# A change to a kernel

A Trainium2 kernel in raw Bass. Each change is traced through the code before it is run; then its result is given, and at the end why.

## The inputs

From the reference program:

~~~python
kernel_name = 'mk_early_fusion_d2_tok_img512_r4_581f2e'
~~~

The reference program's inputs, by name, type and shape:

~~~text
x: float32 [32, 3, 112, 112]
txt: float32 [32, 77, 128]
L0_tok_W_patch: float32 [768, 128]
L0_tok_b_patch: float32 [128]
L0_tok_pos_embed: float32 [1, 49, 128]
L0_tok_W_coord: float32 [128, 8]
L0_tok_b_coord: float32 [8]
L0_tok_W_spinor: float32 [128, 4]
L0_tok_b_spinor: float32 [4]
L0_tok_W_embed: float32 [8, 128]
L0_tok_b_embed: float32 [128]
L0_tok_ln_gamma: float32 [128]
L0_tok_ln_beta: float32 [128]
L0_tok_W_out: float32 [128, 128]
L0_tok_b_out: float32 [128]
L0_attn_W_dq: float32 [128, 64]
L0_attn_W_uq: float32 [64, 128]
L0_attn_W_qr: float32 [64, 16]
L0_attn_W_dkv: float32 [128, 85]
L0_attn_W_ukv: float32 [85, 256]
L0_attn_W_kr: float32 [128, 16]
L0_attn_W_o: float32 [128, 128]
L0_attn_q_ln_g: float32 [64]
L0_attn_q_ln_b: float32 [64]
L0_attn_kv_ln_g: float32 [85]
L0_attn_kv_ln_b: float32 [85]
L0_ffn_expert_sel: float32 [32, 128]
L0_ffn_keys: float32 [32, 128, 128]
L0_ffn_values: float32 [32, 128, 128]
L1_attn_w_qkv: float32 [384, 128]
L1_attn_w_agg: float32 [128, 128]
L1_attn_b_agg: float32 [128]
L1_ffn_Wq: float32 [1024, 128]
L1_ffn_bq: float32 [1024]
L1_ffn_keys: float32 [8, 2, 128, 64]
L1_ffn_w_down_embed: float32 [16384, 128]
L1_ffn_w_up_embed: float32 [16384, 128]
~~~

## The kernel

This version passes the check below. Parts that the changes do not touch are left out, as marked.

~~~python
import math
from contextlib import ExitStack
import concourse.bass as bass
import numpy as np
from concourse import mybir
F32 = mybir.dt.float32
BF16 = mybir.dt.bfloat16
U32 = mybir.dt.uint32
I32 = mybir.dt.int32
ALU = mybir.AluOpType
ACT = mybir.ActivationFunctionType
AXX = mybir.AxisListType.X
B, D = 32, 128
PAIRS = B // 2
IMG, PATCH, CH = 112, 16, 3
SIDE = IMG // PATCH
NTOK = SIDE * SIDE
NTXT = 77
S = NTOK + NTXT
KCH = CH * PATCH * PATCH // 128
DC, DS = 8, 4
# ... lines 22 to 32 left out
QUARTERS = 2 * KPT // QK
HK = QK // 2
LANES, HALFTOK = 128, S // 2
# ... lines 36 to 44 stand in the diff
RSQRT_MAGIC = float(0x5F1FFFF9)
RSQRT_STEPS = [(0.703952253, 0.703952253 * 2.38924456), (0.5 * (1 + 3.2e-7), 1.5 * (1 + 3.2e-7))]
# ... lines 47 to 81 stand in the diff
        a_v b_hnT2 b_q a_expsa b_k a_expsb a_pTa a_pTb b_v b_expsa b_expsb b_pTa b_pTb b_oT a_oT
        b_hnT3 b_qha b_qhb b_softmax
# ... lines 84 to 95 stand in the diff
            "w_q": (RQ, 256), "w_k": (RKV, 256), "w_kr": (128, 256), "w_v": (RKV, D), "w_o": (128, D),
            "rope_q": (128, S), "rope_k": (128, S), "mask": (S, S)},
    "moe": {"sel": (128, E0), "iota": (S, E0), "keys": (128, E0 * H0), "values": (128, E0 * D)},
    "at1": {"w_q": (128, 256), "w_k": (128, 256), "w_v": (128, D), "w_o": (128, D), "b_o": (1, D)},
    "pk": {"w_q": (128, PH * 128), "b_q": (128, PH), "keys": (128, PH * NE), "iota": (S, TOPK),
           "lane": (S, LANES), "nth": (S, GCOLS)},
}
def columns(pack):
    at, out = 0, {}
# ... lines 105 to 109 left out
    def __init__(self, sem, per, credit=0):
        self.sem, self.per, self.credit = sem, per, credit
    def at(self, pair, n):
        return pair * self.per + (n + self.credit)
class Chain:
    def __init__(self, steps, pair, start=0, end=None):
        self.steps, self.pair, self.n, self.sem = steps, pair, start, steps.sem
        self.last = steps.per if end is None else end
    def after(self, n):
        self.n += n
        assert self.n <= self.steps.per
        return self.steps.at(self.pair, self.n)
# ... lines 122 to 125 left out
def fusion_program(nc, patches, txt, packs, rows, out):
    ctx = ExitStack()
    with ctx:
        def sb(name, shape, dt=F32):
            return ctx.enter_context(nc.sbuf_tensor("s_" + name, shape, dt))
        def signal(name, per, credit=0):
            return Signal(ctx.enter_context(nc.semaphore(name)), per, credit)
        where, packed = {}, {}
# ... lines 134 to 138 left out
        def W(pack, name):
            return where[pack, name]
        ident = W("tok", "ident")
        posb = sb("posb", [128, NTOK])
        ident16 = sb("ident16", [S, S], BF16)
        mask16 = sb("mask16", [S, S], BF16)
# ... lines 145 to 177 left out
        selidx = sb("selidx", [S, 2, 8], U32)
# ... lines 179 to 184 left out
        i8 = sb("i8", [S, 2, PH, 2, TOPK], U32)
        sums = sb("sums", [S, PH, TOPK, TOPK])
        best = sb("best", [S, 2 * PH, TOPK])
        bpos = sb("bpos", [S, 2 * PH, TOPK], U32)
        place = [sb(f"place{n}", [S, 2 * PH, TOPK], U32) for n in range(2)]
# ... lines 190 to 193 left out
        tail = sb("tail", [S, 2, GCOLS])
        ez = sb("ez", [S, 2 * PH, TOPK])
        esum = sb("esum", [S, 2 * PH, 1])
# ... lines 197 to 202 stand in the diff
        hcur = sb("hcur", [S, 2, D])
        xd, ga, gb, gu, gt, gv, val = (sb(n, [S, 2, QK]) for n in ("xd", "ga", "gb", "gu", "gt", "gv", "val"))
        yT = sb("yT", [128, 2, S])
# ... lines 206 to 212 stand in the diff
            return moved_rows[:, k // (QUARTERS // 2), :]
        HID_BANKS, QH_BANKS = (2, 5), (5, 2, 3, 5)
        def bank(n, rows_, width):
# ... lines 216 to 221 stand in the diff
        txt_in = signal("txt_in", 16)
        xT_mm = signal("xT_mm", 1)
        xT_sb = signal("xT_sb", 1)
# ... lines 225 to 265 left out
        idx_ready = [signal(f"idx_ready{n}", 1) for n in range(2)]
        idxf_sb = signal("idxf_sb", 2)
        idx_mm = signal("idx_mm", 2)
# ... lines 269 to 275 left out
        yT_sb = signal("yT_sb", 2, credit=2)
        y_mm = signal("y_mm", 2, credit=2)
        y_sb = signal("y_sb", 2, credit=2)
# ... lines 279 to 294 left out
        def _(pool):
            with pool.Fori(0, PAIRS) as pair:
                for k in range(NQ):
                    if k % HQ == 0:
                        pool.wait_ge(idx_ready[k // HQ].sem, idx_ready[k // HQ].at(pair, 1))
                        pool.sem_inc(passed_pool, 1)
                    pool.wait_ge(up_mm.sem, up_mm.at(pair, k - SLOTS + 1))
                    pool.sem_inc(passed_pool, 1)
                    pool.wait_ge(moved[k % SLOTS].sem, moved[k % SLOTS].at(pair, 2 * 16 * (k // SLOTS)))
                    pool.sem_inc(passed_pool, 1)
# ... lines 305 to 311 left out
        def _(sp):
            def load_patches(pair):
                sp.wait_ge(xT_mm.sem, xT_mm.at(pair, 0))
                sp.dma_start(pT[:, :, :].rearrange("p c t -> p (c t)"),
                             patches[bass.ds(pair, 1), :, :].rearrange("a p n -> p (a n)")
                             ).then_inc(patches_in.sem, 16)
            def load_txt(pair):
                sp.wait_ge(h1_sb.sem, h1_sb.at(pair, 0))
                sp.dma_start(h0[NTOK:S, :, :],
                             txt[bass.ds(pair * 2, 2), :, :].rearrange("j s d -> s j d")
                             ).then_inc(txt_in.sem, 16)
            def move(pair, k):
                j, n, at = k // HQ, gathers_of(k), (k % HQ) * QK
                if k % HQ == 0:
                    sp.wait_ge(up_mm.sem, up_mm.at(pair - 1, (j + 1) * HQ))
                    sp.sem_inc(passed_sp, 1)
                sp.wait_ge(gathered[k % SLOTS].sem, gathered[k % SLOTS].at(pair, 16 * n * (k // SLOTS + 1)))
                for half in range(2):
                    sp.dma_start(moved_rows[half * HALFTOK + at:half * HALFTOK + at + n, j, :],
                                 ring[S + half:S + half + 1, k % SLOTS, 0:n, :]
                                 ).then_inc(moved[k % SLOTS].sem, 16)
            def store(pair, j):
                sp.wait_ge(y_sb.sem, y_sb.at(pair, j + 1))
                sp.dma_start(out[bass.ds(pair * 2 + j, 1), :, :].rearrange("a s d -> s (a d)"),
# ... lines 336 to 349 left out
                move(pair, HQ + 3)
            sp.sem_inc(stored[0].sem, 16)
# ... lines 352 to 360 stand in the diff
            sp.dma_start(packed["pk"][:, :], packs["pk"]).then_inc(loaded["pk"].sem, 16)
            for pair in (1, 2):
# ... lines 363 to 365 left out
            with sp.Fori(4, PAIRS) as ahead:
# ... lines 367 to 370 left out
            for j in range(2):
                sp.wait_ge(stored[j].sem, stored[j].at(PAIRS - 1, 16))
        @block.tensor
        def _(pe):
            def mm(out_, lhsT, rhs, start=True, stop=True):
                return pe.matmul(out_, lhsT, rhs, start=start, stop=stop)
            def transposes(src, b, rows_=S):
                for j in range(2):
                    last = pe.transpose(ps[0:src.shape[2], b, j * rows_:(j + 1) * rows_], src[:, j, :],
                                        ident[0:rows_, 0:rows_])
# ... lines 381 to 394 stand in the diff
                last.then_inc(cs_mm.sem, 1)
            def a_ck(pair):
                pe.wait_ge(ck_sb.sem, ck_sb.at(pair, 1))
                pe.sem_inc(passed_pe, 1)
                transposes(ck, 4, NTOK).then_inc(ckT_mm.sem, 1)
            def a_enh(pair):
                pe.wait_ge(ckT_sb.sem, ckT_sb.at(pair, 1))
                for j in range(2):
                    o_ = ps[0:NTOK, 4, j * D:(j + 1) * D]
                    mm(o_, xT[:, j, :], ident, True, False)
                    last = mm(o_, ckT[:, j, :], W("tok", "w_emb"), False, True)
                last.then_inc(xenh_mm.sem, 1)
            def a_xnT(pair):
                pe.wait_ge(xn_sb.sem, xn_sb.at(pair, 1))
                pe.sem_inc(passed_pe, 1)
                transposes(xn, 4, NTOK).then_inc(xnT_mm.sem, 1)
            def a_h0(pair):
                pe.wait_ge(xnT_sb.sem, xnT_sb.at(pair, 1))
                for j in range(2):
                    o_ = ps[0:NTOK, 4, j * D:(j + 1) * D]
                    mm(o_, xnT[:, j, :], W("tok", "w_out"), True, False)
                    last = mm(o_, W("tok", "ones")[:, 0:NTOK], W("tok", "b_out"), False, True)
                last.then_inc(h0_mm.sem, 1)
            def a_hnT(pair):
                pe.wait_ge(hnA_sb.sem, hnA_sb.at(pair, 1))
                transposes(hnA, 4).then_inc(hnTA_mm.sem, 1)
            def a_down(pair):
                if isinstance(pair, int):
                    pe.wait_ge(loaded["at0"].sem, 16)
                pe.wait_ge(hnTA_sb.sem, hnTA_sb.at(pair, 1))
                for j in range(2):
                    last = mm(ps[0:S, 4, j * 149:(j + 1) * 149], hnTA[:, j, :], W("at0", "w_down"))
                last.then_inc(down_mm.sem, 1)
            def a_cT(pair):
                pe.wait_ge(cn_sb.sem, cn_sb.at(pair, 1))
                pe.sem_inc(passed_pe, 1)
                for j in range(2):
                    pe.transpose(ps[0:RQ, 4, j * S:(j + 1) * S], cn[:, j, 0:RQ], ident[0:S, 0:S])
                    last = pe.transpose(ps[0:RKV, 4, (2 + j) * S:(3 + j) * S], cn[:, j, RQ:RQ + RKV],
                                        ident[0:S, 0:S])
                last.then_inc(cT_mm.sem, 1)
            def a_q(pair):
                pe.wait_ge(cT_sb.sem, cT_sb.at(pair, 1))
                for g in range(2):
                    last = mm(ps[:, 4, g * 2 * S:(g + 1) * 2 * S], W("at0", "w_q")[:, g * 128:(g + 1) * 128],
                              cqT[:, :, :])
                last.then_inc(qkv_mm[0].sem, 1)
            def a_k(pair):
                pe.wait_ge(qk_sb[0].sem, qk_sb[0].at(pair, 1))
                for g in range(2):
                    o_ = ps[:, 4, g * 2 * S:(g + 1) * 2 * S]
                    mm(o_, W("at0", "w_k")[:, g * 128:(g + 1) * 128], ckvT[:, :, :], True, False)
                    last = mm(o_, W("at0", "w_kr")[:, g * 128:(g + 1) * 128], hnTA[:, :, :], False, True)
                last.then_inc(qkv_mm[0].sem, 1)
            def a_v(pair):
                pe.wait_ge(qk_sb[0].sem, qk_sb[0].at(pair, 2))
                for j in range(2):
                    last = mm(ps[0:S, 4, j * D:(j + 1) * D], ckvT[:, j, :], W("at0", "w_v"))
                last.then_inc(qkv_mm[0].sem, 1)
            def head_scores(n, part):
                for c in (2 * part, 2 * part + 1):
                    j, g = SLOT_OF[c]
                    for b in range(4):
                        r = HROWS * b
                        last = mm(ps[0:S, b, c * S:(c + 1) * S], qT[r:r + HROWS, g, j, :],
# ... lines 460 to 465 stand in the diff
                for b in range(4):
                    mm(ps[0:S, b, 0:HB * S].rearrange("p (h s) -> p h s", h=HB), ident16[:, :],
                       mask16[:, :].unsqueeze(1).broadcast_to([S, HB, S]), True, False)
# ... lines 469 to 476 left out
            def prob_transposes(pair, n, part):
                for b in (2 * part, 2 * part + 1):
                    pe.wait_ge(exp_sb[n].sem, exp_sb[n].at(pair, b + 1))
                    for h in range(HB):
                        last = pe.transpose(ps[0:S, b, h * S:(h + 1) * S], prob[:, b * HB + h, :],
# ... lines 482 to 487 stand in the diff
                    for c, (j, g) in enumerate(SLOT_OF):
                        h = j * HEADS + g * HB + b
                        last = mm(ps[0:S, to, h * (DH + 1):(h + 1) * (DH + 1)], probT[:, b * HB + c, :],
# ... lines 491 to 496 left out
            def output_projection(pair, n, to):
                pe.wait_ge(oT_sb[n].sem, oT_sb[n].at(pair, 1))
                for j in range(2):
                    o_ = ps[0:S, to, j * D:(j + 1) * D]
                    last = mm(o_, oT[n][:, j, :], W(f"at{n}", "w_o"), True, n == 0)
                    if n == 1:
                        last = mm(o_, W("tok", "ones")[:, 0:S], W("at1", "b_o"), False, True)
# ... lines 504 to 507 left out
            def b_logits(pair):
                if isinstance(pair, int):
                    pe.wait_ge(loaded["moe"].sem, 16)
                pe.wait_ge(hnTB_sb.sem, hnTB_sb.at(pair, 1))
                for j in range(2):
                    last = mm(ps[0:S, 5, j * E0:(j + 1) * E0], hnTB[:, j, :], W("moe", "sel"))
                last.then_inc(logit_mm.sem, 1)
            def moe(n):
                def step(pair):
                    if n < STEPS:
# ... lines 518 to 521 left out
                        for q in range(EG):
                            e = n * EG + q
                            last = mm(ps[:, HID_BANKS[n % 2], q * 2 * S:(q + 1) * 2 * S],
# ... lines 525 to 539 left out
            def b_q(pair):
                if isinstance(pair, int):
                    pe.wait_ge(loaded["at1"].sem, 16)
# ... lines 543 to 547 left out
            def b_k(pair):
# ... lines 549 to 553 left out
            def b_v(pair):
# ... lines 555 to 558 left out
            def b_qh(pair, part):
                if isinstance(pair, int):
                    pe.wait_ge(loaded["pk"].sem, 16)
# ... lines 562 to 584 left out
            def spread(j):
                def lanes(pair):
                    pe.wait_ge(idxf_sb.sem, idxf_sb.at(pair, j + 1))
                    mm(idx_ps[:, j, :], ident[0:S, :], idxf[:, j, 0:GCOLS], True, False)
                    mm(idx_ps[:, j, :], W("pk", "lane"), tail[:, j, :], False, True).then_inc(idx_mm.sem, 1)
                return lanes
            def e_up(k, part):
                def up(pair):
                    j = k // HQ
                    pe.wait_ge(scaled_sb.sem, scaled_sb.at(pair, 2 * k + part + 1))
                    if k % HQ == 0 and part == 0:
                        pe.wait_ge(yT_sb.sem, yT_sb.at(pair, j - 1))
                    for r in range(part * HK, (part + 1) * HK):
                        last = pe.matmul(ps[0:D, 7, j * S:(j + 1) * S], row_of(k, r)[:, D:2 * D],
                                         ident[0:S, 0:S], start=k % HQ == 0 and r == 0,
# ... lines 600 to 603 left out
            def e_back(j):
                def back(pair):
                    pe.wait_ge(yT_sb.sem, yT_sb.at(pair, j + 1))
                    pe.wait_ge(y_sb.sem, y_sb.at(pair, j))
                    pe.transpose(ps[0:S, 6, 2 * D:3 * D], yT[:, j, :], ident).then_inc(y_mm.sem, 1)
                return back
            def pieces(with_a):
                return {
                    "a_x": a_x, "a_cs": a_cs, "a_ck": a_ck, "a_enh": a_enh, "a_xnT": a_xnT, "a_h0": a_h0,
                    "a_hnT": a_hnT, "a_down": a_down, "a_cT": a_cT, "a_q": a_q, "a_k": a_k, "a_v": a_v,
                    "a_scoresa": a_scores_a, "a_scoresb": lambda p: scores_b(p, 0),
                    "a_pTa": lambda p: prob_transposes(p, 0, 0), "a_pTb": lambda p: prob_transposes(p, 0, 1),
                    "a_pva": lambda p: weighted_values(p, 0, 4, 0), "a_pvb": lambda p: weighted_values(p, 0, 4, 1),
                    "a_oT": lambda p: output_transposes(p, 0, 4), "a_out": lambda p: output_projection(p, 0, 4),
                    "b_hnT1": lambda p: b_hnT(p, 1, 5), "b_hnT2": lambda p: b_hnT(p, 2, 5),
                    "b_hnT3": lambda p: b_hnT(p, 3, 5), "b_logits": b_logits,
                    "b_q": b_q, "b_k": b_k, "b_v": b_v,
                    "b_scoresa": lambda p: b_scores_a(p, with_a), "b_scoresb": lambda p: scores_b(p, 1),
                    "b_pTa": lambda p: prob_transposes(p, 1, 0), "b_pTb": lambda p: prob_transposes(p, 1, 1),
                    "b_pva": lambda p: weighted_values(p, 1, 5, 0), "b_pvb": lambda p: weighted_values(p, 1, 5, 1),
                    "b_oT": lambda p: output_transposes(p, 1, 5), "b_out": lambda p: output_projection(p, 1, 5),
                    "b_qha": lambda p: b_qh(p, 0), "b_qhb": lambda p: b_qh(p, 1),
                    "b_keys0a": b_keys(0), "b_keys1a": b_keys(1),
# ... lines 627 to 637 stand in the diff
            with pe.Fori(1, PAIRS - 2) as pair:
                run(SCHEDULE["pe"], pieces(True), z=pair - 1, e=pair, b=pair + 1, a=pair + 2)
            run(SCHEDULE["pe"], pieces(False), z=PAIRS - 3, e=PAIRS - 2, b=PAIRS - 1)
# ... lines 641 to 643 left out
        def _(act):
            def copy(out_, in_, scale=1.0):
                return act.activation(out_, in_, ACT.Copy, scale=scale)
            def flat(t):
                return t.rearrange("p j s -> p (j s)")
            def a_ck(pair):
                act.wait_ge(ckT_mm.sem, ckT_mm.at(pair, 1))
                copy(flat(ckT[:, :, :]), bank(4, DC + 1, 2 * NTOK)).then_inc(ckT_sb.sem, 1)
            def a_xnT(pair):
                act.wait_ge(xnT_mm.sem, xnT_mm.at(pair, 1))
                act.activation(flat(xnT[:, :, :]), bank(4, 128, 2 * NTOK), ACT.Identity,
                               scale=W("tok", "ln_g"), bias=W("tok", "ln_b")).then_inc(xnT_sb.sem, 1)
            def a_hnT(pair):
# ... lines 657 to 662 stand in the diff
                act.activation(flat(ckvT[:, :, :]), ps[0:RKV, 4, 2 * S:4 * S], ACT.Identity,
                               scale=W("at0", "kv_g"), bias=W("at0", "kv_b")).then_inc(cT_sb.sem, 1)
            def values(pair, n, from_):
                act.wait_ge(qkv_mm[n].sem, qkv_mm[n].at(pair, 3))
                copy(vA[n][:, :, 0:DH], bank(from_, S, 2 * D).rearrange("p (h d) -> p h d", d=DH)
                     ).then_inc(v_sb[n].sem, 1)
            def exps(pair, n, part):
                act.wait_ge(nmx_sb[n].sem, nmx_sb[n].at(pair, part + 1))
                for g in range(part * HEADS, (part + 1) * HEADS):
                    last = act.activation(prob[:, g, :], ps[0:S, g // HB, (g % HB) * S:(g % HB + 1) * S],
# ... lines 673 to 675 left out
            def prob_transposes(pair, n, part, with_a=False):
                if with_a:
                    act.wait_ge(pv_mm[0].sem, pv_mm[0].at(pair + 1, 1))
                if n == 0 and (not isinstance(pair, int) or pair >= 2):
                    act.wait_ge(rows_sb.sem, rows_sb.at(pair - 2, 1))
                for b in (2 * part, 2 * part + 1):
                    act.wait_ge(probT_mm[n].sem, probT_mm[n].at(pair, b + 1))
                    copy(flat(probT[:, b * HB:(b + 1) * HB, :]), bank(b, S, HB * S)).then_inc(probT_sb[n].sem, 1)
            def output_transposes(pair, n, from_):
                act.wait_ge(oT_mm[n].sem, oT_mm[n].at(pair, 1))
                copy(flat(oT[n][:, :, :]), bank(from_, 128, 2 * S)).then_inc(oT_sb[n].sem, 1)
            def b_hnT(pair, n, from_):
                act.wait_ge(hnTB_mm.sem, hnTB_mm.at(pair, n))
                copy(flat(hnTB[:, :, :]), bank(from_, 128, 2 * S)).then_inc(hnTB_sb.sem, 1)
            def b_logits(pair):
                act.wait_ge(logit_mm.sem, logit_mm.at(pair, 1))
                act.activation(flat(el[:, :, :]), bank(5, S, 2 * E0), ACT.Exp, scale=-1.0).then_inc(el_sb.sem, 1)
            def moe(n):
                def step(pair):
# ... lines 695 to 697 left out
                    act.activation(hidT[:, n % 2, :, :, :].rearrange("p e j s -> p (e j s)"),
                                   bank(HID_BANKS[n % 2], 128, EG * 2 * S), ACT.Relu).then_inc(hid_sb.sem, 1)
                return step
            def b_q(pair, with_a):
# ... lines 702 to 706 left out
            def b_k(pair):
# ... lines 708 to 710 left out
            def b_qh(pair, part):
                if isinstance(pair, int):
                    act.wait_ge(loaded["pk"].sem, 16)
# ... lines 714 to 737 left out
            def e_back(j):
                def back(pair):
                    act.wait_ge(up_mm.sem, up_mm.at(pair, (j + 1) * HQ))
                    act.wait_ge(y_mm.sem, y_mm.at(pair - 1, j + 1))
                    copy(yT[:, j, :], ps[0:D, 7, j * S:(j + 1) * S]).then_inc(yT_sb.sem, 1)
                return back
            def pieces(with_a):
                return {
                    "a_ck": a_ck, "a_xnT": a_xnT, "a_hnT": a_hnT, "a_cT": a_cT, "a_v": lambda p: values(p, 0, 4),
                    "a_expsa": lambda p: exps(p, 0, 0), "a_expsb": lambda p: exps(p, 0, 1),
                    "a_pTa": lambda p: prob_transposes(p, 0, 0), "a_pTb": lambda p: prob_transposes(p, 0, 1),
                    "a_oT": lambda p: output_transposes(p, 0, 4),
                    "b_hnT1": lambda p: b_hnT(p, 1, 5), "b_hnT2": lambda p: b_hnT(p, 2, 5),
                    "b_hnT3": lambda p: b_hnT(p, 3, 5), "b_logits": b_logits,
                    "b_q": lambda p: b_q(p, with_a), "b_k": b_k, "b_v": lambda p: values(p, 1, 5),
                    "b_expsa": lambda p: exps(p, 1, 0), "b_expsb": lambda p: exps(p, 1, 1),
                    "b_pTa": lambda p: prob_transposes(p, 1, 0, with_a),
                    "b_pTb": lambda p: prob_transposes(p, 1, 1, with_a),
                    "b_oT": lambda p: output_transposes(p, 1, 5),
                    "b_qha": lambda p: b_qh(p, 0), "b_qhb": lambda p: b_qh(p, 1), "b_softmax": lambda p: key_exps(p, 0),
                    "x_softmax": lambda p: key_exps(p, 1),
                    **{f"m{n}": moe(n) for n in range(STEPS)},
                    **{f"{ez_of(k)}_dots{k}b": e_dots(k) for k in range(NQ)},
                    **{f"{ez_of(k)}_values{k}{x}": e_values(k, part)
# ... lines 762 to 772 stand in the diff
            with act.Fori(1, PAIRS - 2) as pair:
                run(SCHEDULE["act"], pieces(True), z=pair - 1, e=pair, b=pair + 1, a=pair + 2)
# ... lines 775 to 778 left out
        def _(dve):
            def norm(c, t, srcs, dsts, done):
# ... lines 781 to 784 left out
                dve.sem_inc(passed_dve, 1)
# ... lines 786 to 807 left out
            def a_x(c, pair):
# ... lines 809 to 812 left out
            def a_cs(c, pair):
# ... lines 814 to 818 left out
                dve.tensor_tensor(sq[:, :, :], cs[:, :, DC:], cs[:, :, DC:], ALU.mult).then_inc(c.sem, 1)
                dve.wait_ge(c.sem, c.after(1))
                dve.tensor_reduce(ck[:, :, DC:DC + 1], sq[:, :, :], AXX, ALU.add).then_inc(c.sem, 1)
# ... lines 822 to 824 left out
            def a_enh(c, pair):
# ... lines 826 to 828 left out
            def a_h0(c, pair):
# ... lines 830 to 835 left out
            def a_down(c, pair):
# ... lines 837 to 863 left out
            def a_out(c, pair):
# ... lines 865 to 867 left out
            def b_norm1(c, pair):
                dve.wait_ge(h1_sb.sem, h1_sb.at(pair, 1))
                norm_pair(c, 1, h1, hnB, hnB_sb)
            def b_router(c, pair):
# ... lines 872 to 876 left out
                dve.sem_inc(passed_dve, 1)
# ... lines 878 to 880 left out
                dve.sem_inc(passed_dve, 1)
# ... lines 882 to 893 left out
            def moe(n):
                def step(c, pair):
# ... lines 896 to 908 left out
                    dve.sem_inc(moe_sb.sem, 1)
                return step
            def b_norm2(c, pair):
                norm_pair(c, 1, h1, hnB, hnB_sb)
            def b_out(c, pair):
# ... lines 914 to 921 left out
            def b_keys(j):
                def top(c, pair):
                    for m in range(2):
                        dve.wait_ge(sub_mm.sem, sub_mm.at(pair, j * 2 + m + 1))
                        dve.sem_inc(passed_dve, 1)
# ... lines 927 to 930 left out
            def b_places(j):
                def places(c, pair):
                    dve.wait_ge(c.sem, c.after(0))
                    dve.sem_inc(passed_dve, 1)
# ... lines 935 to 939 left out
            def b_best(j):
                def best_sums(c, pair):
                    grid = [S, PH, TOPK, TOPK]
                    dve.tensor_tensor(sums[:, :, :, :], s8[:, j, :, 0, :].unsqueeze(3).broadcast_to(grid),
                                      s8[:, j, :, 1, :].unsqueeze(2).broadcast_to(grid), ALU.add
                                      ).then_inc(c.sem, 1)
                    dve.wait_ge(c.sem, c.after(1))
                    dve.sem_inc(passed_dve, 1)
                    for h in range(PH):
                        dve.max(best[:, j * PH + h, :], sums[:, h, :, :].rearrange("p a b -> p (a b)")
                                ).then_inc(c.sem, 1)
                    dve.wait_ge(c.sem, c.after(PH))
                    dve.sem_inc(passed_dve, 1)
                    for h in range(PH):
                        dve.max_index(bpos[:, j * PH + h, :], best[:, j * PH + h, :],
                                      sums[:, h, :, :].rearrange("p a b -> p (a b)")).then_inc(c.sem, 1)
                    dve.wait_ge(c.sem, c.after(PH))
                return best_sums
            def b_rows(j):
                def best_rows(c, pair):
                    hs = slice(j * PH, (j + 1) * PH)
                    grid = [S, PH, TOPK, TOPK]
                    dve.tensor_scalar(place[0][:, hs, :], bpos[:, hs, :], 3, None, ALU.logical_shift_right
                                      ).then_inc(c.sem, 1)
                    dve.tensor_scalar(place[1][:, hs, :], bpos[:, hs, :], 7, None, ALU.bitwise_and
                                      ).then_inc(c.sem, 1)
                    dve.wait_ge(sub_read.sem, sub_read.at(pair, 2 * j + 2))
                    for t in range(2):
                        dve.wait_ge(c.sem, c.after(1))
                        dve.tensor_tensor(onehot[t], place[t][:, hs, :].unsqueeze(3).broadcast_to(grid),
                                          W("pk", "iota").unsqueeze(1).unsqueeze(1).broadcast_to(grid),
                                          ALU.is_equal).then_inc(c.sem, 1)
                    for t in range(2):
                        dve.wait_ge(c.sem, c.after(1))
                        dve.tensor_tensor(onehot[t], onehot[t], i8[:, j, :, t, :].unsqueeze(2).broadcast_to(grid),
                                          ALU.mult).then_inc(c.sem, 1)
                    for t in range(2):
                        dve.wait_ge(c.sem, c.after(1))
                        dve.tensor_reduce(picked[t][:, :, :], onehot[t], AXX, ALU.add).then_inc(c.sem, 1)
                    dve.wait_ge(c.sem, c.after(2))
                    dve.scalar_tensor_tensor(idxf[:, j, :], picked[0][:, :, :].rearrange("p h k -> p (h k)"),
                                             float(NE), picked[1][:, :, :].rearrange("p h k -> p (h k)"),
                                             ALU.mult, ALU.add).then_inc(c.sem, 1)
                    dve.wait_ge(c.sem, c.after(1))
                    if j == 1:
                        dve.sem_inc(rows_sb.sem, 1)
                    dve.tensor_scalar(tail[:, j, :], W("pk", "nth"), idxf[:, j, GCOLS:KPT], None, ALU.mult
                                      ).then_inc(idxf_sb.sem, 1)
                return best_rows
            def softmax(c, pair, j, weights):
# ... lines 990 to 993 left out
                if j == 1 and (not isinstance(pair, int) or pair > 0):
# ... lines 995 to 1000 left out
                                  esum[:, hs, :].broadcast_to([S, PH, TOPK]), ALU.mult).then_inc(c.sem, 1)
                dve.wait_ge(c.sem, c.after(1))
# ... lines 1003 to 1010 stand in the diff
                dve.tensor_copy(qcur, qnext[:, :, :]).then_inc(c.sem, 1)
                dve.tensor_copy(hcur[:, :, :], h2[:, :, :]).then_inc(c.sem, 1)
                dve.wait_ge(c.sem, c.after(3))
            def e_dots(k, part):
                def dots(c, pair):
# ... lines 1016 to 1018 left out
                    if part == 1 and gathers_of(k) < QK:
                        for n in range(SLOTS):
                            dve.sem_inc(passed_dve, 1)
# ... lines 1022 to 1048 left out
            def e_sum(j):
                def total(c, pair):
                    dve.wait_ge(y_mm.sem, y_mm.at(pair, j + 1))
                    dve.wait_ge(stored[j].sem, stored[j].at(pair, 0))
                    dve.tensor_tensor(y[:, j, :], hcur[:, j, :], ps[0:S, 6, 2 * D:3 * D], ALU.add
                                      ).then_inc(y_sb.sem, 1)
                return total
            def chains(order, z=None, e=None, b=None, a=None):
# ... lines 1057 to 1063 left out
                table = {
                    "a_x": a_x, "a_cs": a_cs, "a_enh": a_enh, "a_h0": a_h0, "a_down": a_down,
                    "a_q": lambda c, p: rope(p, 1, qT, "rope_q", with_b),
                    "a_k": lambda c, p: rope(p, 2, kT, "rope_k", with_b),
                    "a_scoresb": lambda c, p: maxima(p, 0),
                    "a_pvb": lambda c, p: normalized(c, p, 0, 4), "a_out": a_out,
                    "b_norm1": b_norm1, "b_router": b_router, "b_norm2": b_norm2,
                    "b_scoresb": lambda c, p: maxima(p, 1), "b_pvb": lambda c, p: normalized(c, p, 1, 5),
# ... lines 1072 to 1078 stand in the diff
                    **{f"m{n}": moe(n) for n in range(1, STEPS + 1)},
                    **{f"{ez_of(k)}_dots{k}{x}": e_dots(k, part)
# ... lines 1081 to 1089 left out
            for n in range(2):
                dve.memset(vA[n][:, :, DH:DH + 1], 1.0).then_inc(consts.sem, 1)
            dve.sem_inc(y_sb.sem, 2)
            dve.wait_ge(loaded["tok"].sem, 16)
            dve.tensor_scalar(posb[:, :], W("tok", "pos"), W("tok", "b_patch"), None, ALU.add
                              ).then_inc(consts.sem, 1)
            dve.wait_ge(consts.sem, N_CONSTS)
# ... lines 1097 to 1104 left out
def _pack(pack, parts):
    cols, width = columns(pack)
    out = np.zeros((128, width), np.float32)
    for name, (r, n) in PACKS[pack].items():
        out[0:r, cols[name]:cols[name] + n] = parts[name].reshape(r, n)
    return out
def _rope_tables():
# ... lines 1112 to 1116 left out
    for rows_ in (tq, tk):
# ... lines 1118 to 1120 left out
        out.append(a.reshape(128, S))
# ... lines 1122 to 1124 left out
def _head_rows(w, rope=None, order=None):
    n = (w if w is not None else rope).shape[0]
    out = np.zeros((n, HEADS, HROWS), np.float32)
    if w is not None:
        out[:, :, 0:DH] = w.reshape(n, HEADS, DH)
    if rope is not None:
        out[:, :, DH:DH + 8] = rope.reshape(n, HEADS, 2)[:, :, order]
    return out.reshape(n, HEADS * HROWS)
def _layouts(i):
    i = {k: np.asarray(v) for k, v in i.items()}
    tq, tk = _rope_tables()
    tq = tq * np.float32(1 / math.sqrt(DH + 2))
    s, t = np.arange(S)[None, :], np.arange(S)[:, None]
# ... lines 1138 to 1145 stand in the diff
            "w_emb": np.concatenate([i["L0_tok_W_embed"], i["L0_tok_b_embed"][None]], 0),
            "ident": np.eye(128, dtype=np.float32), "ln_g": i["L0_tok_ln_gamma"], "ln_b": i["L0_tok_ln_beta"],
            "w_out": i["L0_tok_W_out"], "b_out": i["L0_tok_b_out"], "ones": np.ones(128, np.float32)},
        "at0": {
# ... lines 1150 to 1155 left out
            "rope_q": tq, "rope_k": tk, "mask": np.where(s > t, np.float32(MASKED), np.float32(0.0))},
# ... lines 1157 to 1163 left out
        "pk": {
            "w_q": i["L1_ffn_Wq"].T, "b_q": i["L1_ffn_bq"].reshape(PH, 128).T,
            "keys": i["L1_ffn_keys"].transpose(1, 3, 0, 2),
            "iota": np.tile(np.arange(TOPK, dtype=np.float32)[None], (S, 1)),
            "lane": (np.arange(LANES)[None] == S + np.arange(S)[:, None] // HALFTOK).astype(np.float32),
            "nth": (np.arange(GCOLS)[None] == np.arange(S)[:, None] % HALFTOK).astype(np.float32)},
    }
    x = i["x"].reshape(PAIRS, 2, CH, SIDE, PATCH, SIDE, PATCH).transpose(0, 2, 4, 6, 1, 3, 5)
    x = x.reshape(PAIRS, KCH, 128, 2 * NTOK).transpose(0, 2, 1, 3).reshape(PAIRS, 128, KCH * 2 * NTOK)
    return {
# ... lines 1174 to 1176 left out
        **{"pack_" + k: _pack(k, v) for k, v in packs.items()},
# ... lines 1178 to 1189 left out
~~~

## The check

Each version is built for the chip and then run in the instruction-level simulator with its race detector on. The run must end, and the outputs must be finite and agree with the reference within bounds. A version can fail by a data race, a semaphore race, a deadlock, NaN or inf, wrong values, a read of memory that it has not written, or a refusal by the build. The simulator fills memory that was never written with NaN and refuses most reads of bytes that still belong to an earlier tile. The race detector takes semaphore waits and drains, with what follows from them, as order. Queue order serves between TensorE's matmuls and transposes, except in the row-tile case below; on another engine it does not order a compute instruction's write after an earlier compute instruction's read, whatever the distance. It also counts as data races, when nothing orders them, two engines on one PSUM bank and 32-partition quadrant, reads included; two matmuls from different row tiles of one tiling mode into one bank and quadrant; and two Pool instructions in which different Q7 cores both read or both write the same 16 partitions, the cores being counted from each operand's start partition. A wait on an engine's compute instruction covers its earlier compute instructions. Most reads of SBUF or PSUM bytes last written under another tensor's name are refused, padding included.

## Change 1, to the kernel above

~~~diff
--- before.py
+++ after.py
@@ -36,9 +36,9 @@
 GCOLS = KPT - 1
 def gathers_of(k):
     return QK - 1 if k % (QUARTERS // 2) == QUARTERS // 2 - 1 else QK
-A_STEPS, B_STEPS, E_STEPS, X_STEPS = 45, 175, 155, 29
+A_STEPS, B_STEPS, E_STEPS, X_STEPS = 45, 202, 155, 3
 E_MAIN = E_STEPS - (QK + 3)
-N_CONSTS = 5
+N_CONSTS = 3
 SLOTS = 4
 EPS = 1e-5
 MASKED = -1e30
@@ -47,35 +47,34 @@
 GELU_A, GELU_B = math.sqrt(2 / math.pi), 0.044715 * math.sqrt(2 / math.pi)
 SCHEDULE = {
     "pe": """
-        a_x b_hnT1 a_cs z_up7a b_logits a_ck m0 a_enh z_up7b m1 m2 z_back1 a_xnT m3 a_h0 m4 m5 a_hnT m6 a_down
+        a_x b_hnT1 a_cs b_logits a_ck m0 a_enh m1 m2 z_up7a a_xnT m3 a_h0 z_up7b m4 m5 z_back1 a_hnT m6 a_down
         m7 m8 a_cT m9 m10 m11 a_q m12 m13 m14 m15 m16 a_k e_up0a a_v a_scoresa a_scoresb b_hnT2 e_up0b
-        b_q a_pTa x_spread1 b_k a_pTb a_pva a_pvb b_v b_scoresa b_scoresb e_up1a e_up1b e_up2a b_pTa b_pTb b_pva
-        b_pvb b_oT b_out a_oT e_up2b e_up3a b_hnT3 e_up3b b_qha b_qhb e_back0 b_keys0a b_keys1a a_out b_spread0 e_up4a
-        e_up4b e_up5a e_up5b e_up6a e_up6b
+        b_q a_pTa b_k a_pTb a_pva a_pvb b_v b_scoresa b_scoresb e_up1a e_up1b b_pTa b_pTb b_pva b_pvb
+        b_oT e_up2a b_out a_oT e_up2b b_hnT3 b_qha b_qhb b_keys0a e_up3a e_up3b b_keys1a e_back0 b_spread0
+        a_out e_up4a e_up4b b_spread1 e_up5a e_up5b e_up6a e_up6b
     """.split(),
     "act": """
-        z_dots7b z_values7a z_values7b b_hnT1 b_logits a_ck m0 m1 m2 z_back1 a_xnT m3 m4 m5 a_hnT m6 m7 m8 m9
+        b_hnT1 b_logits a_ck m0 z_dots7b m1 z_values7a m2 z_values7b a_xnT m3 m4 m5 z_back1 a_hnT m6 m7 m8 m9
         a_cT m10 m11 e_dots0b m12 m13 m14 m15 e_values0a e_values0b a_v b_hnT2 a_expsa a_expsb b_q
-        x_softmax a_pTa a_pTb b_k e_dots1b e_values1a e_values1b b_v e_dots2b e_values2a b_expsa
-        b_expsb b_pTa b_pTb e_values2b e_dots3b e_values3a b_oT e_values3b e_dots4b b_hnT3 b_qha b_qhb e_back0
-        a_oT e_values4a e_values4b e_dots5b b_softmax e_values5a e_values5b e_dots6b e_values6a
-        e_values6b
+        x_softmax a_pTa a_pTb b_k e_dots1b b_v e_values1a e_values1b b_expsa b_expsb e_dots2b b_pTa b_pTb
+        e_values2a e_values2b b_oT a_oT b_hnT3 b_qha b_qhb e_dots3b e_values3a e_values3b e_back0 e_dots4b
+        e_values4a e_values4b b_softmax e_dots5b e_values5a e_values5b e_dots6b e_values6a e_values6b
     """.split(),
     "dve": """
-        z_dots7a z_dots7b z_values7a b_norm1 a_x a_cs b_router a_enh m1 m2 m3 z_sum1 e_take a_h0 m4
-        e_dots0a m5 m6 a_down m7 m8 m9 e_dots0b m10 m11 a_q e_values0a m12 m13 m14 m15 m16 a_k b_norm2
-        x_best1a a_scoresb x_best1b x_softmax x_idx1 e_dots1a e_dots1b e_values1a e_dots2a a_pvb
-        e_dots2b e_values2a e_dots3a b_scoresb e_dots3b e_values3a b_pvb e_dots4a b_out e_dots4b
-        e_sum0 e_values4a e_dots5a e_dots5b b_keys0a b_keys0b b_best0a b_best0b b_keys1a b_keys1b
-        a_out e_values5a b_idx0 b_softmax e_dots6a e_dots6b e_values6a
+        b_norm1 a_x a_cs b_router z_dots7a z_dots7b x_idx1 a_enh z_values7a m1 m2 m3 a_h0 m4 m5 z_sum1 e_take
+        m6 a_down m7 e_dots0a m8 m9 m10 e_dots0b m11 a_q e_values0a m12 m13 m14 m15 m16 a_k b_norm2
+        a_scoresb x_softmax e_dots1a e_dots1b e_values1a a_pvb e_dots2a b_scoresb e_dots2b e_values2a b_pvb
+        e_dots3a b_out e_dots3b b_keys0a e_values3a b_keys0b b_best0a b_best0b b_keys1a b_idx0 b_keys1b
+        e_dots4a e_dots4b e_sum0 b_best1a e_values4a b_best1b a_out b_kept1 e_dots5a e_dots5b b_softmax e_values5a
+        e_dots6a e_dots6b e_values6a
     """.split(),
 }
 START = {
     "pe": """
         a_x b_hnT1 a_cs b_logits a_ck m0 a_enh m1 m2 a_xnT m3 a_h0 m4 m5 a_hnT m6 a_down m7 m8 a_cT m9
         m10 a_q m11 m12 m13 m14 m15 m16 a_k a_v a_scoresa b_hnT2 a_scoresb b_q b_k a_pTa a_pTb b_v
-        b_scoresa b_scoresb a_pva a_pvb b_pTa b_pTb b_pva b_pvb b_oT a_oT b_out b_hnT3 a_out b_qha
-        b_qhb b_keys0a b_keys1a b_spread0
+        b_scoresa b_scoresb a_pva a_pvb b_pTa b_pTb b_pva b_pvb b_oT b_out a_oT b_hnT3 b_qha
+        b_qhb b_keys0a a_out b_keys1a b_spread0 b_spread1
     """.split(),
     "act": """
         b_hnT1 b_logits a_ck m0 m1 m2 a_xnT m3 m4 m5 m6 a_hnT m7 m8 a_cT m9 m10 m11 m12 m13 m14 m15
@@ -84,12 +83,13 @@
     """.split(),
     "dve": """
         b_norm1 a_x a_cs b_router a_enh m1 m2 m3 a_h0 m4 m5 m6 a_down m7 m8 m9 m10 m11 m12 m13 m14 a_q
-        m15 m16 a_k b_norm2 a_scoresb b_scoresb a_pvb b_pvb b_out a_out b_keys0a b_keys0b b_best0a
-        b_best0b b_idx0 b_keys1a b_keys1b b_softmax
+        m15 m16 a_k b_norm2 a_scoresb b_scoresb a_pvb b_pvb b_out b_keys0a b_keys0b b_best0a
+        b_best0b b_idx0 b_keys1a b_keys1b a_out b_best1a b_best1b b_kept1 b_softmax
     """.split(),
 }
 PACKS = {
-    "tok": {"w_patch": (128, KCH * D), "pos": (128, NTOK), "b_patch": (128, 1), "w_cs": (128, DC + DS),
+    "patch": {"w_patch": (128, KCH * D)},
+    "tok": {"pos": (128, NTOK), "b_patch": (128, 1), "w_cs": (128, DC + DS),
             "b_cs": (NTOK, DC + DS), "w_emb": (DC + 1, D), "ident": (128, 128), "ln_g": (128, 1),
             "ln_b": (128, 1), "w_out": (128, D), "b_out": (1, D), "ones": (1, 128)},
     "at0": {"w_down": (128, RQ + RKV), "q_g": (RQ, 1), "q_b": (RQ, 1), "kv_g": (RKV, 1), "kv_b": (RKV, 1),
@@ -197,6 +197,7 @@
         wnext = sb("wnext", [S, KPT])
         qnext = sb("qnext", [S, 2, D])
         idx = sb("idx", [LANES, 2, GCOLS], U32)
+        idx_next = sb("idx_next", [LANES, GCOLS], U32)
         ring = sb("ring", [LANES, SLOTS, QK, 2 * D])
         moved_rows = sb("moved_rows", [S, 2, 2 * D])
         wcur = sb("wcur", [S, 2, KPT])
@@ -206,7 +207,7 @@
         y = sb("y", [S, 2, D])
         ps = ctx.enter_context(nc.psum_tensor("ps", [128, 8, 512], F32))
         qcur = ps[0:S, 6, 0:2 * D].rearrange("p (j d) -> p j d", j=2)
-        idx_ps = ps[0:LANES, 6, 3 * D:3 * D + 2 * GCOLS].rearrange("p (j c) -> p j c", j=2)
+        idx_ps = ps[0:LANES, 5, 0:2 * GCOLS].rearrange("p (j c) -> p j c", j=2)
         def row_of(k, r):
             if r < gathers_of(k):
                 return ring[0:S, k % SLOTS, r, :]
@@ -216,6 +217,7 @@
             return ps[0:rows_, n, 0:width]
         loaded = {pack: signal("loaded_" + pack, 0) for pack in PACKS}
         consts = signal("consts", 0)
+        mask_sb = signal("mask_sb", 0)
         passed_pool, passed_pe, passed_dve, passed_sp = (
             ctx.enter_context(nc.semaphore("passed_" + e)) for e in ("pool", "pe", "dve", "sp"))
         patches_in = signal("patches_in", 16)
@@ -352,9 +354,9 @@
             sp.sem_inc(stored[1].sem, 16)
             for n in range(SLOTS):
                 sp.sem_inc(moved[n].sem, 2 * 2 * 16)
-            sp.dma_start(packed["tok"][:, :], packs["tok"]).then_inc(loaded["tok"].sem, 16)
             load_patches(0)
             load_txt(0)
+            sp.dma_start(packed["tok"][:, :], packs["tok"]).then_inc(loaded["tok"].sem, 16)
             sp.dma_start(packed["at0"][:, :], packs["at0"]).then_inc(loaded["at0"].sem, 16)
             sp.dma_start(packed["moe"][:, :], packs["moe"]).then_inc(loaded["moe"].sem, 16)
             sp.dma_start(packed["at1"][:, :], packs["at1"]).then_inc(loaded["at1"].sem, 16)
@@ -381,14 +383,16 @@
                 return last
             def a_x(pair):
                 if isinstance(pair, int):
-                    pe.wait_ge(loaded["tok"].sem, 16)
+                    pe.wait_ge(loaded["patch"].sem, 16)
                 pe.wait_ge(patches_in.sem, patches_in.at(pair, 16))
                 pe.wait_ge(h1_sb.sem, h1_sb.at(pair, 0))
                 for c in range(KCH):
-                    last = mm(bank(4, 128, 2 * NTOK), W("tok", "w_patch")[:, c * D:(c + 1) * D],
+                    last = mm(bank(4, 128, 2 * NTOK), W("patch", "w_patch")[:, c * D:(c + 1) * D],
                               pT[:, c, :], c == 0, c == KCH - 1)
                 last.then_inc(xT_mm.sem, 1)
             def a_cs(pair):
+                if isinstance(pair, int):
+                    pe.wait_ge(loaded["tok"].sem, 16)
                 pe.wait_ge(xT_sb.sem, xT_sb.at(pair, 1))
                 for j in range(2):
                     last = mm(ps[0:NTOK, 4, j * 12:(j + 1) * 12], xT[:, j, :], W("tok", "w_cs"))
@@ -460,6 +464,8 @@
                                   kT[r:r + HROWS, g, j, :], n == 1, n == 1 or c == 3)
                 return last
             def a_scores_a(pair):
+                if isinstance(pair, int):
+                    pe.wait_ge(mask_sb.sem, 2)
                 pe.wait_ge(qk_sb[0].sem, qk_sb[0].at(pair, 2))
                 if not isinstance(pair, int) or pair > 0:
                     pe.wait_ge(moe_sb.sem, moe_sb.at(pair - 1, STEPS))
@@ -482,6 +488,8 @@
                                             ident[0:S, 0:S])
                     last.then_inc(probT_mm[n].sem, 1)
             def weighted_values(pair, n, to, part):
+                if isinstance(pair, int):
+                    pe.wait_ge(consts.sem, N_CONSTS)
                 pe.wait_ge(v_sb[n].sem, v_sb[n].at(pair, 1))
                 for b in (2 * part, 2 * part + 1):
                     pe.wait_ge(probT_sb[n].sem, probT_sb[n].at(pair, b + 1))
@@ -627,11 +635,10 @@
                     **{f"m{n}": moe(n) for n in range(STEPS + 1)},
                     **{f"{ez_of(k)}_up{k}{x}": e_up(k, part) for k in range(NQ) for part, x in enumerate("ab")},
                     "e_back0": e_back(0), "z_back1": e_back(1),
-                    "b_spread0": spread(0), "x_spread1": spread(1),
+                    "b_spread0": spread(0), "b_spread1": spread(1),
                 }
             pe.sem_inc(up_mm.sem, NQ)
             pe.sem_inc(y_mm.sem, 2)
-            pe.wait_ge(consts.sem, N_CONSTS)
             run(SCHEDULE["pe"], pieces(True), a=0)
             run(START["pe"], pieces(True), b=0, a=1)
             run(SCHEDULE["pe"], pieces(True), e=0, b=1, a=2)
@@ -657,6 +664,9 @@
                 act.wait_ge(hnTA_mm.sem, hnTA_mm.at(pair, 1))
                 copy(flat(hnTA[:, :, :]), bank(4, 128, 2 * S)).then_inc(hnTA_sb.sem, 1)
             def a_cT(pair):
+                if isinstance(pair, int) and pair == 0:
+                    act.wait_ge(loaded["at0"].sem, 16)
+                    copy(mask16[:, :], W("at0", "mask")).then_inc(mask_sb.sem, 1)
                 act.wait_ge(cT_mm.sem, cT_mm.at(pair, 1))
                 act.activation(flat(cqT[:, :, :]), ps[0:RQ, 4, 0:2 * S], ACT.Identity,
                                scale=W("at0", "q_g"), bias=W("at0", "q_b"))
@@ -762,11 +772,10 @@
                        for k in range(NQ) for part, x in enumerate("ab")},
                     "e_back0": e_back(0), "z_back1": e_back(1),
                 }
+            act.dma_start(packed["patch"][:, :], packs["patch"]).then_inc(loaded["patch"].sem, 16)
+            act.sem_inc(yT_sb.sem, 2)
             act.wait_ge(loaded["tok"].sem, 16)
-            act.wait_ge(loaded["at0"].sem, 16)
-            act.sem_inc(yT_sb.sem, 2)
-            copy(ident16[:, :], ident[0:S, 0:S]).then_inc(consts.sem, 1)
-            copy(mask16[:, :], W("at0", "mask")).then_inc(consts.sem, 1)
+            copy(ident16[:, :], ident[0:S, 0:S]).then_inc(mask_sb.sem, 1)
             run(SCHEDULE["act"], pieces(True), a=0)
             run(START["act"], pieces(True), b=0, a=1)
             run(SCHEDULE["act"], pieces(True), e=0, b=1, a=2)
@@ -1003,8 +1012,15 @@
             def indices(c, pair, j):
                 if not isinstance(pair, int) or pair > 0:
                     dve.wait_ge(gathered[SLOTS - 1].sem, gathered[SLOTS - 1].at(pair - 1, (j + 1) * 16 * (QK - 1)))
-                dve.wait_ge(idx_mm.sem, idx_mm.at(pair, j + 1))
-                dve.tensor_copy(idx[:, j, :], idx_ps[:, j, :]).then_inc(idx_ready[j].sem, 1)
+                if j == 0:
+                    dve.wait_ge(idx_mm.sem, idx_mm.at(pair, 1))
+                    dve.tensor_copy(idx[:, 0, :], idx_ps[:, 0, :]).then_inc(idx_ready[0].sem, 1)
+                else:
+                    dve.tensor_copy(idx[:, 1, :], idx_next[:, :]).then_inc(idx_ready[1].sem, 1)
+            def b_kept1(c, pair):
+                dve.wait_ge(idx_mm.sem, idx_mm.at(pair, 2))
+                dve.tensor_copy(idx_next[:, :], idx_ps[:, 1, :]).then_inc(c.sem, 1)
+                dve.wait_ge(c.sem, c.after(1))
             def e_take(c, pair):
                 dve.wait_ge(y_sb.sem, y_sb.at(pair, 0))
                 dve.tensor_copy(wcur[:, 0, :], wnext[:, :]).then_inc(c.sem, 1)
@@ -1072,7 +1088,7 @@
                     "b_out": b_out,
                     "b_best0a": b_best(0), "b_best0b": b_rows(0), "b_idx0": lambda c, p: indices(c, p, 0),
                     "b_softmax": lambda c, p: softmax(c, p, 0, wnext[:, :]),
-                    "x_best1a": b_best(1), "x_best1b": b_rows(1), "x_idx1": lambda c, p: indices(c, p, 1),
+                    "b_best1a": b_best(1), "b_best1b": b_rows(1), "b_kept1": b_kept1, "x_idx1": lambda c, p: indices(c, p, 1),
                     "x_softmax": lambda c, p: softmax(c, p, 1, wcur[:, 1, :]),
                     **{f"b_keys{j}a": b_keys(j) for j in range(2)}, **{f"b_keys{j}b": b_places(j) for j in range(2)},
                     "e_take": e_take, "e_sum0": e_sum(0), "z_sum1": e_sum(1),
@@ -1138,8 +1154,8 @@
     kv = i["L0_attn_W_ukv"]
     w1 = i["L1_attn_w_qkv"].reshape(3, D, D).transpose(0, 2, 1)
     packs = {
+        "patch": {"w_patch": i["L0_tok_W_patch"].reshape(KCH, 128, D).transpose(1, 0, 2)},
         "tok": {
-            "w_patch": i["L0_tok_W_patch"].reshape(KCH, 128, D).transpose(1, 0, 2),
             "pos": i["L0_tok_pos_embed"][0].T, "b_patch": i["L0_tok_b_patch"],
             "w_cs": np.concatenate([i["L0_tok_W_coord"], i["L0_tok_W_spinor"]], 1),
             "b_cs": np.tile(np.concatenate([i["L0_tok_b_coord"], i["L0_tok_b_spinor"]])[None], (NTOK, 1)),
~~~

### Trace

1. Hunks in diff order.
 - Constants: B_STEPS 175→202, X_STEPS 29→3, N_CONSTS 5→3.
 - SCHEDULE: new orders on PE, ACT and DVE; START: new orders on PE and DVE. The j=1 selection moves from phase x to phase b; `b_spread1` and `b_kept1` appear.
 - PACKS and `_layouts`: `w_patch` moves to its own pack "patch".
 - `idx_next` [128, GCOLS] U32 is added. `idx_ps` moves from bank 6 to bank 5.
 - `mask_sb` is added; SP loads patches and text before "tok".
 - PE: waits in `a_x`, `a_cs`, `a_scores_a` and `weighted_values`; the start-up `consts` wait goes.
 - ACT: `mask16` is copied in `a_cT`, "patch" is loaded from the ACT queue, and the start-up at0 wait goes.
 - DVE: `indices(1)` copies from `idx_next`; `b_kept1` fills it.

2. Step counts. `b_best` takes 1+PH+PH steps and `b_rows` takes 2+2+2+2+1 = 9. With PH=8 that is 17+9 = 26. X falls by 26 (29→3), and B rises by 26 plus 1 for `b_kept1` (175→202). PH=8 and TOPK=8 give KPT=64 and GCOLS=63, so `idx_ps` takes 126 columns of one 512-column bank. All counts agree.

3. Start-up constants. `N_CONSTS` now counts two `vA` memsets and `posb`: 3. The two ACT copies go to `mask_sb`, and `pe.wait_ge(mask_sb.sem, 2)` needs both. `ident16` and `mask16` are read by the mask matmuls, and pair 0 passes that wait first. `vA` ones are read only in `weighted_values`, behind `pe.wait_ge(consts.sem, N_CONSTS)`.

4. Who now covers the packs? PE `a_x` reads only `W("patch", ...)`, behind `loaded["patch"]`. `a_cs` waits for "tok" before `w_cs` and all later uses of `ident` in queue order. ACT still waits for "tok"; its at0 wait now stands in `a_cT` for pair 0, ahead of `mask` and `q_g`. DVE's rope tables follow `qkv_mm`, which PE raises after `a_down` waited on `loaded["at0"]`. A DMA issued from ACT is HWDGE and legal. The allocation and input lists of the packs are left out; `loaded` is built over PACKS.

5. Bank 5 as a home for `idx_ps`: does another engine touch it meanwhile? `b_spread0` waits for `idxf_sb`, raised by `b_best0b`, which follows `b_keys0a`'s wait on `sub_mm`. Those products need the ACT copies of the query heads, the last bank-5 reads of `b_qhb`. `b_idx0` then reads after `idx_mm`. PE next runs `a_out` (bank 4) and `e_up4` (bank 7). `b_spread1` waits for the second `idxf_sb`, raised by a DVE instruction after `b_idx0`, so that read is over. `b_kept1` reads after `idx_mm` 2. The next bank-5 write is `b_hnT1` of the next round, which needs `hnB_sb` from `b_norm1`, later on DVE than `b_kept1`. Closed there.

6. One bank-5 question stays: the banks of the `b_keys` products are in left-out lines. DVE `b_keys1a` may read while PE runs `b_spread0`, so a j=1 product in bank 5 would collide. The printed lines name only `HID_BANKS`, `QH_BANKS` and the `5` arguments for bank 5; none places a key product there.

7. Accumulation. `mm(idx_ps[:, j, :], ident[0:S, :], ..., True, False)` clears the bank's written-bits, as the Trainium skill's PSUM page states. Group j=0 is complete by then, and the data stay; group 1 finishes before another start.

8. Bank 6 without the old order. PE `e_back0` writes columns 256..383 there while DVE dots may read `qcur` (the dots body is left out; assume they do). Formerly ACT ran `e_dots4b` before `e_back0`, which held PE back. Now ACT runs `e_back0` first. Does DVE `e_dots4a` meet PE's transpose? DVE runs `b_idx0` before `e_dots4a`, and `b_idx0` waits for `idx_mm` of `b_spread0`, which PE issues after `e_back0`. The write is finished. On the earlier side, ACT passed `e_dots3b` before `e_back0`, so DVE's k=3 reads are over. For z, ACT `z_back1` follows `z_dots7b`, and `e_take` follows `z_sum1`. Closed on both sides.

9. `idx_next`. Written by `b_kept1` in round i for pair b, awaited by `c.after(1)`, read by `x_idx1` in round i+1 with e equal to that pair. The first write is in START for pair 0, the first read in the round e=0. The next `b_kept1` write follows many chain waits on later DVE instructions (for instance in `b_rows`), which cover the `x_idx1` read. The U32 copy is of row numbers that came from fp32, so it is exact below 2^24.

10. `idx[:, 1, :]` is written earlier in the round. The wait on `gathered[SLOTS - 1]` for pair-1 at 2·16·15 covers k=7; k=4..6 were awaited by the dots on DVE beforehand. `idx[:, 0, :]` is likewise behind k=3's gathers, with `e_dots3b` earlier on DVE.

11. `rows_sb` and the one-hot scratch. ACT's `prob_transposes` for n=0 waits for `rows_sb.at(pair - 2, 1)`, which suggests scratch shared with `probT`. Pair b's j=1 rows now finish in round i; the next n=0 write is for pair b+2, and its wait names exactly pair b. Before the scratch write DVE has passed `a_pvb` and `b_pvb`, so PE's reads are over. `best[:, PH:]` is read by `x_softmax` before the next `b_best1a`.

12. Deadlock at the top of a round. DVE runs `z_dots7b` after `b_router`; ACT takes `z_dots7b` after `m0`; DVE `z_values7a` needs that and `a_enh`. PE reaches `a_enh` after `m0`, with `ckT_sb` from ACT `a_ck` earlier. PE `z_up7a` follows `m2`; ACT `z_values7a` precedes ACT `m2`. PE `z_back1` after `m5` needs ACT `z_back1` after `m5`; DVE `z_sum1` after `m5`. No cycle.

13. Middle and end. ACT `b_v` needs PE `b_v`, behind `a_pva`, already fed by ACT `a_pTa`/`a_pTb`. PE `e_up1a` needs ACT `e_values1a`, ahead of `b_expsa`. PE `e_up2a` needs ACT `e_values2a`, ahead of `b_oT`. PE `e_up3a` needs DVE `e_values3a`, behind `b_keys0a`, which PE issued earlier. `b_idx0` needs `b_spread0`, fed by `b_best0b` before it. `b_kept1` needs `b_spread1` behind `e_up4b`, fed by DVE `e_values4a` earlier. START: `b_idx0` waits for `b_spread0` behind `a_out` and `b_keys1a`; `oT` comes from ACT, and neither needs a later DVE piece. SP's loop order is partly left out; pool's k=4 gather needs only `up_mm` 1, `moved` of k=0 and the earlier `idx_ready[1]`.

14. Weighing. No fault follows from the printed lines. The riskiest access is PE `e_back0` in bank 6 beside the dots, closed by `dve.wait_ge(idx_mm.sem, idx_mm.at(pair, 1))`. The remaining risk is a bank conflict in bank 5 through the unseen key banks, then a hang through SP's unseen order. A pass is the forecast.

Verdict before the run: it passes the check (chance of passing: 74 in 100).

### Result

The version failed with a data race.

~~~text
PsumBankConflict: PSUM bank conflict (core 0): DVE READ(ps) and the earlier PE WRITE(ps) both use PSUM bank 6, partitions 0-31, and nothing orders them: the earlier instruction is PE instruction #6815 and engine DVE is only synchronized with PE instructions through #6766.
Prior Instruction I-3083 :  PE Matmult wait:S[y_sb]>=32 out=[dt.float32@ps_set+3328:[[4096, 126], [1, 128]]] in=[dt.float32@s_w_tok_set+202:[[716, 128], [1, 128]], dt.float32@s_yT_set:[[252, 128], [1, 126]]] start_tensor_calc=True stop_tensor_calc=True is_transpose=True tile_size=(128, 128) tile_position=(0, 0)  update:S[y_mm]++1
Current Instruction I-8293 : DVE TENSOR_TENSOR_REDUCE wait:S[gathered0]>=8192 out=[dt.float32@s_ring_set:[[16384, 126], [1, 128]], dt.float32@s_xd_set:[[32, 126], [1, 1]]] in=[dt.float32@s_ring_set:[[16384, 126], [1, 128]], dt.float32@ps_set+3200:[[4096, 126], [1, 128]], 0, 1] isa_opcode=174 verify=True op_name=TENSOR_TENSOR_REDUCE rd1_en=True subdim=0 shape=CustomDveShape.TTSS imm2=0.0 row=1 perf_max=0 stateful=False 
~~~

## Trying a fix

DVE's TENSOR_TENSOR_REDUCE reads `ps_set+3200`: bank 6, column 128, so `qcur` for j=1. PE's transpose wrote `ps_set+3328`, column 256, the target of `e_back0`. Its `S[y_sb]>=32` is `y_sb.at(15, 0)` = 15·2+0+2, so this is the last pair; the `gathered0` wait makes the reader likely `e_dots4a`. Step 8 closed this pair through `b_idx0`, but with e=15 no pair b is left, so that wait is not emitted. The change put ACT's `e_back0` before `e_dots4b`, removing the old order. A repair needs an e-phase wait on `y_mm` before `e_dots4a`: `e_sum0` has it and stands two pieces too late. Restoring ACT's order would deadlock: `e_back0` precedes `b_spread0` on PE, and `b_idx0` precedes `e_dots4a` on DVE. On the z side `z_sum1` already precedes `e_take`.

~~~diff
--- before.py
+++ after.py
@@ -66,5 +66,5 @@
         a_scoresb x_softmax e_dots1a e_dots1b e_values1a a_pvb e_dots2a b_scoresb e_dots2b e_values2a b_pvb
         e_dots3a b_out e_dots3b b_keys0a e_values3a b_keys0b b_best0a b_best0b b_keys1a b_idx0 b_keys1b
-        e_dots4a e_dots4b e_sum0 b_best1a e_values4a b_best1b a_out b_kept1 e_dots5a e_dots5b b_softmax e_values5a
+        e_sum0 e_dots4a e_dots4b b_best1a e_values4a b_best1b a_out b_kept1 e_dots5a e_dots5b b_softmax e_values5a
         e_dots6a e_dots6b e_values6a
     """.split(),
~~~

`e_sum0` waits for `y_mm.at(pair, 1)`, raised by the transpose itself, so every j=1 dot follows that write, with or without a pair b. The transpose needs only k=3 work, which DVE issues earlier, and ACT's `e_back0` precedes `e_dots4b`, so no cycle appears. `e_sum0` uses no chain step, so counts stay. The wait on `stored[0]` names the previous pair's store. SP's order is partly unseen, and a later fault in the final rounds could remain. Chance of passing: 88 in 100.

The patched version passed the check.

The run confirms the repair; it was not run on a chip. It cures the fault: `e_sum0` waits for the transpose in drain rounds too. The pass bears out the reader, since `e_dots4a` and `e_dots4b` are the only pieces that the patch puts behind `e_sum0`. It adds an order that the fault does not need: `e_dots4a` now also waits behind the `stored[0]` wait. The try's "needs an e-phase wait" is too strong, since putting the transpose behind the dots would serve. "needs only k=3 work" omits the waits on `y_mm` and `y_sb` of the pair before. The bodies of the dots pieces and the calls of the round with e=15 are left out, so it is inferred that ACT's `e_dots4b` waits for DVE's dots.

## Why change 1 failed

The deciding rule goes by bank and quadrant, whatever the columns; it is in the message and on the Trainium skill's PSUM page. Before the change, ACT's `e_dots4b` stood ahead of its `e_back0`, so the copy that PE's transpose waits for came after those dots in every round. On a chip, an overlap raises `PSUM_COLLISION` and can corrupt the read; whether timing makes them overlap was not run.

The trace in hindsight. Step 8 went wrong. It picked the right pair of accesses and asked the right question, then closed it with "DVE runs `b_idx0` before `e_dots4a`, and `b_idx0` waits for `idx_mm`". That holds only in rounds where phase b runs; it was assumed for every round.

The printed calls show otherwise: `run(SCHEDULE["pe"], pieces(False), z=PAIRS - 3, e=PAIRS - 2, b=PAIRS - 1)` uses up the last b, so pair `PAIRS - 1` must run its e phase without one. Striking the `b_` names from the DVE list of the failing version leaves `e_dots3b e_values3a e_dots4a` with no wait on PE's transpose; in the patched version `e_sum0` stands there.

Step 8 noticed that the old ACT order had held PE back, but accepted a substitute from another phase. Steps 12 and 13 likewise walked full rounds and START but no drain round, and step 14 rested on the false closure. Step 2's counts hold.

To carry over. When a reordered software pipeline leaves two engines ordered only by a wait in another phase's piece, strike that phase's names from the schedule and retest the pair in the fill and drain rounds, in PSUM by bank and quadrant rather than by column.
